# A change to a kernel

A Trainium2 kernel in raw Bass. Each change is traced through the code before it is run; then its result is given, and at the end why.

## The inputs

From the reference program:

~~~python
kernel_name = 'mk_seq_preln_d1_jaxref_r8_8a84ef'
~~~

The reference program's inputs, by name, type and shape:

~~~text
L0_attn_x: float32 [8, 512, 128]
L0_attn_W_qkv: float32 [384, 128]
L0_attn_b_qkv: float32 [384]
L0_attn_W_proj: float32 [128, 128]
L0_attn_b_proj: float32 [128]
L0_ffn_Wg: float32 [128, 8]
L0_ffn_alpha: float32 [8]
L0_ffn_ln_w: float32 [8, 128]
L0_ffn_ln_b: float32 [8, 128]
L0_ffn_fc1_w: float32 [8, 128, 512]
L0_ffn_fc1_b: float32 [8, 512]
L0_ffn_fc2_w: float32 [8, 512, 128]
L0_ffn_fc2_b: float32 [8, 128]
~~~

## The kernel

This version passes the check below.

~~~python
from contextlib import ExitStack
import numpy as np
import concourse.bass as bass
from concourse import mybir
F32, F32R, BF16, U32 = mybir.dt.float32, mybir.dt.float32r, mybir.dt.bfloat16, mybir.dt.uint32
ALU = mybir.AluOpType
ACT = mybir.ActivationFunctionType
AX = mybir.AxisListType
P = 128
EPS = 1e-5
NEG = -3.0e38
PARTS = 3
Q_PRODUCTS = ((0, 3, 0, 0), (3, 2, 1, 0), (5, 1, 2, 0))
K_PRODUCTS = ((0, 3, 0, 1), (3, 2, 0, 1), (5, 1, 0, 1))
MAX_ROW = 96
K1, K2 = MAX_ROW, MAX_ROW + PARTS
HPG = 4
UNIT = tuple((blocks, tuple(range(h, h + n))) for blocks, n in ((4, 1), (3, 1), (2, 2), (1, 4))
             for h in range(0, HPG, n))
UNITS = len(UNIT)
ROW_END = tuple(max(u for u in range(UNITS) if UNIT[u][0] == blocks) for blocks in (4, 3, 2, 1))
LAG = 2
PV_LAG = 5
SLOTS = 6
P_RING = 12
H_RING = 4
GATE_RING = 4
def build(nc, x, wqT, wkT, wvT, bq, bk, bv, wpT, bp, wg, alpha, lnwT, lnbT, w1, b1T, w2, b2, out):
    B, T, C = x.shape
    E, F = w1.shape[0], w1.shape[2]
    D = 8
    H = C // D
    NT = T // P
    NG = H // HPG
    G = B * NG
    NK = F // P
    SCALE = float(D) ** -0.5
    extra = {}
    def at(g, u, *stage):
        extra.setdefault((g, u), []).append(stage)
    for b in range(1, B):
        g = NG * (b - 1)
        at(g, 0, "ln_stats", b)
        at(g, 2, "ln_apply", b)
        at(g, 5, "xnT", b)
        at(g, 7, "q", b)
        for i, (dg, u) in enumerate(((0, 8), (0, 9), (0, 10), (1, 0))):
            at(g + dg, u, "split", b, 0, i)
        at(g + 1, 1, "stack", b, 0)
        at(g + 1, 2, "k", b)
        for i, u in enumerate((4, 5, 6, 8)):
            at(g + 1, u, "split", b, 1, i)
        at(g + 1, 9, "stack", b, 1)
        at(g + 2, 7, "v", b)
    for g in range(G):
        at(g + 1, 2, "maxT", g)
        at(g + 1, 3, "max_parts", g)
        at(g + LAG + 1, PV_LAG, "pv_out", g)
        at(g + LAG + 1, 8, "oT", g)
        if g % NG == NG - 1:
            b = g // NG
            at(g + LAG, 0, "residual", b)
            at(g + LAG + 1, 10, "onT", b)
            at(g + LAG + 2, 3, "proj", b)
    at(3, 9, "hidden_bias")
    for e in range(E):
        at(5 + e, 7, "scale_w1", e)
    ROUTE = ("r_stats1", "r_xf", "r_z", "xfT", "zT", "gate", "r_top", "r_comb", "combT", "fc2_bias")
    for i, r in enumerate(ROUTE):
        at(17 + i, 10, r, 0)
    schedule = [("ln_stats", 0), ("ln_apply", 0), ("xnT", 0), ("q", 0)]
    schedule += [("split", 0, 0, i) for i in range(4)] + [("stack", 0, 0), ("k", 0)]
    schedule += [("split", 0, 1, i) for i in range(4)] + [("stack", 0, 1), ("init_v",), ("v", 0), ("init_stacks",)]
    for g in range(G + LAG + 3):
        for u in range(UNITS):
            n = g * UNITS + u
            if g < G:
                schedule.append(("pass1", n))
            if 0 <= g - LAG < G:
                schedule.append(("pass2", n - LAG * UNITS))
            pg, pu = divmod(n - LAG * UNITS - PV_LAG, UNITS)
            if 0 <= pg < G and pu in ROW_END:
                schedule.append(("pv", pg, ROW_END.index(pu)))
            schedule += extra.pop((g, u), [])
    assert not extra
    ahead = {0: (0,), 1: (1,), 2: (2,), 3: (3, 4), 4: (5,), 5: (6, 7), 6: (8,), 7: (9,)}
    schedule += [("split_w", 0), ("split_w", 1)]
    for i in range(B * E + 2):
        if i < B * E:
            schedule.append(("fc1", i))
            if i + 2 < E:
                schedule.append(("split_w", i + 2))
        if 0 < i <= B * E:
            schedule.append(("fc2", i - 1))
            b, e = divmod(i - 1, E)
            if b + 1 < B:
                schedule += [(ROUTE[r], b + 1) for r in ahead[e]]
        if i >= E + 1 and (i - 1) % E == 0:
            schedule.append(("outT", (i - 1) // E - 1))
    MISC = ("xnT", "q", "k", "v", "maxT", "oT", "onT", "proj", "hidden_bias",
            "xfT", "zT", "gate", "combT", "fc2_bias", "outT")
    misc_no = {}
    for s in schedule:
        if s[0] in MISC:
            misc_no[s] = len(misc_no)
    fills = [s for s in schedule if s[0] in ("pass1", "pass2")]
    slot_no = {s: i for i, s in enumerate(fills)}
    split_no = {}
    for s in schedule:
        if s[0] == "split":
            split_no[s] = len(split_no)
    with ExitStack() as ctx:
        def sb(name, shape, dt=F32, life=ctx):
            return life.enter_context(nc.sbuf_tensor(name, shape, dt))
        def sem(name):
            return ctx.enter_context(nc.semaphore(name))
        slots = ctx.enter_context(nc.psum_tensor("slots", [P, SLOTS, 512], F32))
        acc_bank = ctx.enter_context(nc.psum_tensor("acc_bank", [P, 512], F32))
        misc = ctx.enter_context(nc.psum_tensor("misc", [P, 512], F32))
        ident = sb("ident", [P, P])
        ident_b = sb("ident_b", [P, P], BF16)
        causal = sb("causal", [P, HPG, P], BF16)
        minus_half = sb("minus_half", [P, NT])
        expert_idi = sb("expert_idi", [P, NT, E], mybir.dt.int32)
        expert_ids = sb("expert_ids", [P, NT, E])
        wqkv_s = sb("wqkv_s", [P, 3, P])
        bqk_s = sb("bqk_s", [P, 2])
        bv_s = sb("bv_s", [P, P])
        wp_s = sb("wp_s", [P, P])
        bp_s = sb("bp_s", [P, P])
        wg_s = sb("wg_s", [P, E])
        alpha_s = sb("alpha_s", [P, E])
        lnw_s = sb("lnw_s", [P, E])
        lnb_s = sb("lnb_s", [P, E])
        b1_s = sb("b1_s", [P, E * NK])
        b2_s = sb("b2_s", [E, C])
        w1_s = sb("w1_s", [P, E, F])
        w2_s = sb("w2_s", [P, E, NK * C])
        xt = sb("xt", [P, B * NT, C])
        stats = sb("stats", [P, NT, 6])
        mean_var = sb("mean_var", [P, NT, 2])
        var_eps = sb("var_eps", [P, NT])
        rstd = sb("rstd", [P, NT])
        xf = sb("xf", [P, NT, C])
        z = sb("z", [P, NT, C])
        xfT = sb("xfT", [P, T])
        zT_hi = sb("zT_hi", [P, 2, T], F32R)
        zT_lo = sb("zT_lo", [P, 2, T], F32R)
        gate_in = sb("gate_in", [P, NT, E])
        top = sb("top", [P, NT, E])
        top_at = sb("top_at", [P, NT, E], U32)
        top_atf = sb("top_atf", [P, NT, 2])
        diff = sb("diff", [P, NT])
        second = sb("second", [P, NT])
        denom = sb("denom", [P, NT])
        gates = sb("gates", [P, NT, 2])
        pick = sb("pick", [P, 2, NT, E])
        comb = sb("comb", [P, 2, NT, E])
        combT = sb("combT", [E, T])
        sumT = sb("sumT", [P, 2, T])
        comb_dram = nc.dram_tensor("comb_dram", [B, E, T], F32, kind="Internal").ap()
        with ExitStack() as attention:
            def sb_a(name, shape, dt=F32):
                return sb(name, shape, dt, attention)
            stack = [[sb_a(f"stack_{'qk'[i]}{j}", [P, H, T], BF16) for j in range(2)] for i in range(2)]
            v1 = sb_a("v1", [P, 2, NT, H, 32])
            probs = sb_a("probs", [P, P_RING, 512])
            xn = sb_a("xn", [P, NT, C])
            xnT = sb_a("xnT", [P, T])
            qk32 = sb_a("qk32", [P, 2, T])
            parts = sb_a("parts", [P, 2, PARTS, T], BF16)
            row_max = sb_a("row_max", [P, 2, HPG, NT])
            mx32 = sb_a("mx32", [NT * HPG, 2, P])
            mx_rest = sb_a("mx_rest", [NT * HPG, P])
            mx_parts = sb_a("mx_parts", [NT * HPG, 2, PARTS, P], BF16)
            oT = sb_a("oT", [P, 2, T])
            inv_sum = sb_a("inv_sum", [P, NT, HPG])
            on = sb_a("on", [P, NT, C])
            onT = sb_a("onT", [P, T])
        w_parts = [[sb(f"w{i + 1}_{'hi' if not j else 'lo'}", [P, E, F], F32R) for j in range(2)] for i in range(2)]
        hidden = sb("hidden", [P, H_RING, T])
        hidden_hi = sb("hidden_hi", [P, 2, NK, T], F32R)
        hidden_lo = sb("hidden_lo", [P, 2, NK, T], F32R)
        gate_rows = sb("gate_rows", [P, GATE_RING, T])
        scaled = sb("scaled", [P, 2, T])
        s_x = [sem(f"s_x{b}") for b in range(B)]
        s_wqkv, s_wp, s_w1, s_w2, s_small = (sem(n) for n in ("s_wqkv", "s_wp", "s_w1", "s_w2", "s_small"))
        s_pool = sem("s_pool")
        s_ident = sem("s_ident")
        s_vinit = sem("s_vinit")
        s_zero, s_zero1 = sem("s_zero"), sem("s_zero1")
        s_ln = sem("s_ln")
        s_var = sem("s_var")
        s_rstd = sem("s_rstd")
        s_xn, s_xf, s_z = sem("s_xn"), sem("s_xf"), sem("s_z")
        s_fill = sem("s_fill")
        s_free = sem("s_free")
        s_split = sem("s_split")
        s_stack = [[sem(f"s_stack_{'qk'[i]}{j}") for j in range(2)] for i in range(2)]
        s_pass1, s_max = sem("s_pass1"), sem("s_max")
        s_pass2, s_exp = sem("s_pass2"), sem("s_exp")
        s_cut, s_pv = sem("s_cut"), sem("s_pv")
        s_mpart = sem("s_mpart")
        s_mrow = [sem(f"s_mrow{j}") for j in range(2)]
        s_pvout = sem("s_pvout")
        s_inv = sem("s_inv")
        s_resid = sem("s_resid")
        s_w1s = sem("s_w1s")
        s_diff, s_second, s_comb = sem("s_diff"), sem("s_second"), sem("s_comb")
        s_whi, s_wlo = sem("s_whi"), sem("s_wlo")
        s_zhi = sem("s_zhi")
        s_combst = sem("s_combst")
        s_gate = [sem(f"s_gate{j}") for j in range(GATE_RING)]
        s_h, s_gelu = sem("s_h"), sem("s_gelu")
        s_hhi, s_hlo = sem("s_hhi"), sem("s_hlo")
        s_y, s_scaled, s_sum = sem("s_y"), sem("s_scaled"), sem("s_sum")
        s_done = sem("s_done")
        s_out = sem("s_out")
        def wait(eng, semaphore, value):
            if value > 0:
                eng.wait_ge(semaphore, value)
        def unit_of(n):
            g, u = divmod(n, UNITS)
            blocks, heads = UNIT[u]
            return g, u, blocks * P, heads
        def columns(n, slot):
            _, _, w, heads = unit_of(n)
            return slots[:, slot, 0:len(heads) * w].rearrange("p (h w) -> p h w", w=w)
        def probs_of(n):
            _, _, w, heads = unit_of(n)
            return probs[:, n % P_RING, 0:len(heads) * w].rearrange("p (h w) -> p h w", w=w)
        def wait_slot(eng, stage):
            i = slot_no[stage]
            if i >= SLOTS:
                kind, n = fills[i - SLOTS]
                wait(eng, s_max if kind == "pass1" else s_exp, n + 1)
            return i % SLOTS
        def wait_filled(eng, stage):
            wait(eng, s_fill, misc_no[stage] + 1)
        block = ctx.enter_context(nc.Block())
        def walk(handlers):
            for s in schedule:
                if s[0] in handlers:
                    handlers[s[0]](*s[1:])
        @block.sync
        def _(sp):
            def load_x(b):
                sp.dma_start(xt[:, NT * b:NT * b + NT, :],
                             x[b].rearrange("(n p) c -> p n c", p=P)).then_inc(s_x[b], 16)
            load_x(0)
            for i, w in enumerate((wqT, wkT, wvT)):
                sp.dma_start(wqkv_s[:, i, :], w).then_inc(s_wqkv, 16)
            for i, v in enumerate((bq, bk)):
                sp.dma_start(bqk_s[:, i:i + 1], v.rearrange("(p a) -> p a", a=1)).then_inc(s_wqkv, 16)
            sp.dma_start(bv_s[:, :], bv.rearrange("(a c) -> a c", a=1).broadcast_to([P, C])).then_inc(s_wqkv, 16)
            load_x(1)
            sp.dma_start(wp_s[:, :], wpT).then_inc(s_wp, 16)
            sp.dma_start(bp_s[:, :], bp.rearrange("(a c) -> a c", a=1).broadcast_to([P, C])).then_inc(s_wp, 16)
            sp.dma_start(w1_s[:, :, :], w1.rearrange("e h f -> h e f")).then_inc(s_w1, 16)
            sp.dma_start(lnw_s[:, :], lnwT).then_inc(s_small, 16)
            sp.dma_start(lnb_s[:, :], lnbT).then_inc(s_small, 16)
            sp.dma_start(b1_s[:, :], b1T).then_inc(s_small, 16)
            sp.dma_start(wg_s[:, :], wg).then_inc(s_small, 16)
            sp.dma_start(b2_s[:, :], b2).then_inc(s_small, 16)
            sp.dma_start(alpha_s[:, :], alpha.rearrange("(a c) -> a c", a=1).broadcast_to([P, E])).then_inc(s_small, 16)
            def stack_up(b, i):
                wait(sp, s_split, split_no[("split", b, i, 3)] + 1)
                wait(sp, (s_zero, s_zero1)[b % 2], 1)
                wait(sp, s_pass2, (b - 1) * NG * UNITS)
                for first, count, part, step in (Q_PRODUCTS, K_PRODUCTS)[i]:
                    for j in range(count):
                        r = (first + j) * D
                        sp.dma_start(stack[i][b % 2][r:r + D, :, :], parts[:, i, part + j * step, :])\
                          .then_inc(s_stack[i][b % 2], 16)
                if i == 1 and b == 0:
                    sp.dma_start(w2_s[:, :, :].rearrange("p e (k c) -> p (e k) c", c=C),
                                 w2.rearrange("e (k p) h -> p (e k) h", p=P)).then_inc(s_w2, 16)
                    for later in range(2, B):
                        load_x(later)
            def max_rows(g):
                b, hg = divmod(g, NG)
                wait(sp, s_mpart, 4 * (g + 1))
                for part in range(PARTS):
                    dst = stack[0][b % 2][MAX_ROW + part:MAX_ROW + part + 1, HPG * hg:HPG * hg + HPG, :]
                    sp.dma_start(dst, mx_parts[:, g % 2, part, :]).then_inc(s_mrow[g % 2], 16)
            def store_comb(b):
                wait(sp, s_free, misc_no[("combT", b)] + 1)
                sp.dma_start(comb_dram[b], combT[:, :]).then_inc(s_combst, 16)
            def load_gates(i):
                b, e = divmod(i, E)
                if i == 0:
                    wait(sp, s_pv, G * NT)
                    wait(sp, s_free, misc_no[("proj", B - 1)] + 1)
                if e == 0:
                    wait(sp, s_combst, 16 * (b + 1))
                wait(sp, s_scaled, i + 1 - GATE_RING)
                sp.dma_start(gate_rows[:, i % GATE_RING, :], comb_dram[b, e:e + 1, :].broadcast_to([P, T]))\
                  .then_inc(s_gate[i % GATE_RING], 16)
            def store(b):
                wait(sp, s_done, b + 1)
                sp.dma_start(out[b].rearrange("(n p) c -> p n c", p=P),
                             xt[:, NT * b:NT * b + NT, :]).then_inc(s_out, 16)
            walk({"stack": stack_up, "max_parts": max_rows, "combT": store_comb, "fc1": load_gates, "outT": store})
            sp.wait_ge(s_out, 16 * B)
        @block.tensor
        def _(pe):
            def claim(stage):
                wait(pe, s_free, misc_no[stage])
            def transpose_tiles(stage, src):
                for n in range(NT):
                    mm = pe.transpose(misc[:, n * P:n * P + P], src[:, n, :], ident[:, :])
                mm.then_inc(s_fill, 1)
            def turn_xn(b):
                claim(("xnT", b))
                if b == 0:
                    pe.wait_ge(s_ident, 1)
                wait(pe, s_xn, b + 1)
                transpose_tiles(("xnT", b), xn)
            def project(b, i, name):
                claim((name, b))
                pe.wait_ge(s_wqkv, 16 * 6)
                pe.matmul(misc[:, :], wqkv_s[:, i, :], xnT[:, :], start=True, stop=True).then_inc(s_fill, 1)
            def project_v(b):
                claim(("v", b))
                for n in range(NT):
                    mm = pe.matmul(misc[:, n * P:n * P + P], xnT[:, n * P:n * P + P], wqkv_s[:, 2, :],
                                   start=True, stop=True)
                mm.then_inc(s_fill, 1)
            def pass1(n):
                g, u, w, heads = unit_of(n)
                b, hg = divmod(g, NG)
                slot = wait_slot(pe, ("pass1", n))
                if n % (NG * UNITS) == 0:
                    for i in range(2):
                        pe.wait_ge(s_stack[i][b % 2], 16 * 6 * (b // 2 + 1))
                cols = columns(n, slot)
                blk = w // P - 1
                q, k = stack[0][b % 2], stack[1][b % 2]
                pe.matmul(cols[:, :, w - P:w], ident_b[:, :], causal[:, 0:len(heads), :],
                          start=True, stop=False, skip_group_check=True)
                for i, h in enumerate(heads):
                    hh = HPG * hg + h
                    mm = pe.matmul(cols[:, i, :], q[0:K1, hh, blk * P:blk * P + P], k[0:K1, hh, 0:w],
                                   start=False, stop=True, skip_group_check=True)
                mm.then_inc(s_pass1, 1)
            def pass2(n):
                g, u, w, heads = unit_of(n)
                b, hg = divmod(g, NG)
                slot = wait_slot(pe, ("pass2", n))
                if u == 0:
                    pe.wait_ge(s_mrow[g % 2], 16 * PARTS * (g // 2 + 1))
                cols = columns(n, slot)
                blk = NT - w // P
                q, k = stack[0][b % 2], stack[1][b % 2]
                for i, h in enumerate(heads):
                    hh = HPG * hg + h
                    mm = pe.matmul(cols[:, i, :], k[0:K2, hh, blk * P:blk * P + P], q[0:K2, hh, blk * P:T],
                                   start=True, stop=True)
                mm.then_inc(s_pass2, 1)
            def pv(g, row):
                b, hg = divmod(g, NG)
                last = g * UNITS + ROW_END[row]
                wait(pe, s_cut, last + 1)
                if row == 0:
                    wait(pe, s_pvout, g)
                    wait(pe, s_free, misc_no[("v", b)] + 1)
                for h in range(HPG):
                    u = next(u for u in range(UNITS) if UNIT[u][0] == NT - row and h in UNIT[u][1])
                    p = probs_of(g * UNITS + u)[:, h - UNIT[u][1][0], :]
                    mm = pe.matmul(acc_bank[32 * h:32 * h + 32, row * P:T], v1[:, b % 2, row, HPG * hg + h, :],
                                   p, start=(row == 0), stop=(row == NT - 1), tile_position=(0, 32 * h))
                mm.then_inc(s_pv, 1)
            def turn_max(g):
                claim(("maxT", g))
                wait(pe, s_max, UNITS * (g + 1))
                pe.transpose(misc[0:NT * HPG, 0:P], row_max[:, g % 2, :, :].rearrange("p h n -> p (h n)"), ident[:, :]).then_inc(s_fill, 1)
            def turn_o(g):
                claim(("oT", g))
                wait(pe, s_pvout, g + 1)
                for n in range(NT):
                    mm = pe.transpose(misc[:, n * P:n * P + P], oT[:, g % 2, n * P:n * P + P], ident[:, :])
                mm.then_inc(s_fill, 1)
            def turn_on(b):
                claim(("onT", b))
                transpose_tiles(("onT", b), on)
            def project_out(b):
                claim(("proj", b))
                pe.wait_ge(s_wp, 32)
                for n in range(NT):
                    mm = pe.matmul(misc[:, n * P:n * P + P], onT[:, n * P:n * P + P], wp_s[:, :],
                                   start=True, stop=True)
                mm.then_inc(s_fill, 1)
            def hidden_bias():
                claim(("hidden_bias",))
                pe.wait_ge(s_w1, 16)
                pe.wait_ge(s_small, 16 * 6)
                for e in range(E):
                    for k in range(NK):
                        i = e * NK + k
                        mm = pe.matmul(misc[:, i:i + 1], w1_s[:, e, k * P:k * P + P], lnb_s[:, e:e + 1],
                                       start=True, stop=True)
                mm.then_inc(s_fill, 1)
            def turn_xf(b):
                claim(("xfT", b))
                wait(pe, s_xf, b + 1)
                transpose_tiles(("xfT", b), xf)
            def turn_z(b):
                claim(("zT", b))
                wait(pe, s_z, b + 1)
                transpose_tiles(("zT", b), z)
            def gate(b):
                claim(("gate", b))
                for n in range(NT):
                    mm = pe.matmul(misc[:, n * E:n * E + E], xfT[:, n * P:n * P + P], wg_s[:, :],
                                   start=True, stop=True)
                mm.then_inc(s_fill, 1)
            def turn_comb(b):
                claim(("combT", b))
                wait(pe, s_comb, b + 1)
                for n in range(NT):
                    mm = pe.transpose(misc[0:E, n * P:n * P + P], comb[:, b % 2, n, :], ident[:, :])
                mm.then_inc(s_fill, 1)
            def fc2_bias(b):
                claim(("fc2_bias", b))
                pe.matmul(misc[:, :], b2_s[:, :], combT[:, :], start=True, stop=True).then_inc(s_fill, 1)
            def three_passes(dst, w_hi, w_lo, m_hi, m_lo, first, last):
                pe.matmul(dst, w_hi, m_hi, start=first, stop=False)
                pe.matmul(dst, w_hi, m_lo, start=False, stop=False)
                return pe.matmul(dst, w_lo, m_hi, start=False, stop=last)
            def fc1(i):
                b, e = divmod(i, E)
                if i == 0:
                    wait(pe, s_exp, G * UNITS)
                if b == 0:
                    wait(pe, s_wlo, 2 * e + 2)
                if e == 0:
                    wait(pe, s_free, misc_no[("zT", b)] + 1)
                w_hi, w_lo = w_parts[0]
                for k in range(NK):
                    j = i * NK + k
                    wait(pe, s_gelu, j + 1 - SLOTS)
                    three_passes(slots[:, j % SLOTS, :], w_hi[:, e, k * P:k * P + P], w_lo[:, e, k * P:k * P + P],
                                 zT_hi[:, b % 2, :], zT_lo[:, b % 2, :], True, True).then_inc(s_h, 1)
            def fc2(i):
                e = i % E
                if i == 0:
                    wait(pe, s_pvout, G)
                wait(pe, s_scaled, i)
                w_hi, w_lo = w_parts[1]
                for k in range(NK):
                    wait(pe, s_hlo, NK * i + k + 1)
                    mm = three_passes(acc_bank[:, :], w_hi[:, e, k * C:k * C + C], w_lo[:, e, k * C:k * C + C],
                                      hidden_hi[:, i % 2, k, :], hidden_lo[:, i % 2, k, :], k == 0, k == NK - 1)
                mm.then_inc(s_y, 1)
            def turn_out(b):
                claim(("outT", b))
                wait(pe, s_sum, E * (b + 1))
                for n in range(NT):
                    mm = pe.transpose(misc[:, n * P:n * P + P], sumT[:, b % 2, n * P:n * P + P], ident[:, :])
                mm.then_inc(s_fill, 1)
            walk({"xnT": turn_xn, "q": lambda b: project(b, 0, "q"), "k": lambda b: project(b, 1, "k"),
                  "v": project_v, "pass1": pass1, "pass2": pass2, "pv": pv, "maxT": turn_max, "oT": turn_o,
                  "onT": turn_on, "proj": project_out, "hidden_bias": hidden_bias, "xfT": turn_xf,
                  "zT": turn_z, "gate": gate, "combT": turn_comb, "fc2_bias": fc2_bias, "fc1": fc1, "fc2": fc2,
                  "outT": turn_out})
        @block.scalar
        def _(act):
            def copy_misc(stage, dst):
                wait_filled(act, stage)
                act.activation(dst, misc[:, :], ACT.Copy).then_inc(s_free, 1)
            def turn_xn(b):
                copy_misc(("xnT", b), xnT[:, :])
            def biased(b, i, name):
                wait_filled(act, (name, b))
                if b > 0:
                    wait(act, s_split, split_no[("split", b - 1, i, 3)] + 1)
                act.activation(qk32[:, i, :], misc[:, :], ACT.Identity, bias=bqk_s[:, i:i + 1]).then_inc(s_free, 1)
            def split(b, i, step):
                if step == 0 and b > 0:
                    act.wait_ge(s_stack[i][(b - 1) % 2], 16 * 6 * ((b - 1) // 2 + 1))
                if step == 0:
                    wait(act, s_free, misc_no[(("q", b), ("k", b))[i]] + 1)
                if step % 2 == 0:
                    wait(act, s_split, split_no[("split", b, i, step)])
                    act.activation(parts[:, i, step // 2, :], qk32[:, i, :], ACT.Copy).then_inc(s_split, 1)
            def pass2(n):
                slot = slot_no[("pass2", n)] % SLOTS
                wait(act, s_pass2, n + 1)
                if n >= P_RING:
                    old_g, old_u = divmod(n - P_RING, UNITS)
                    row = next(r for r in range(NT) if old_u <= ROW_END[r])
                    wait(act, s_pv, NT * old_g + row + 1)
                act.activation(probs_of(n), columns(n, slot), ACT.Exp, scale=SCALE).then_inc(s_exp, 1)
            def pv_out(g):
                wait(act, s_pv, NT * (g + 1))
                if g >= 2:
                    wait(act, s_fill, misc_no[("oT", g - 2)] + 1)
                act.activation(oT[:, g % 2, :], acc_bank[:, :], ACT.Copy).then_inc(s_pvout, 1)
            def second_gate(b):
                wait(act, s_diff, b + 1)
                act.activation(second[:, :], diff[:, :], ACT.Exp).then_inc(s_second, 1)
            def split_w(e):
                if e == 0:
                    wait(act, s_pass2, G * UNITS)
                    act.wait_ge(s_w2, 16)
                wait(act, s_w1s, e + 1)
                act.activation(w_parts[0][0][:, e, :], w1_s[:, e, :], ACT.Copy).then_inc(s_whi, 1)
                act.activation(w_parts[1][0][:, e, :], w2_s[:, e, :], ACT.Copy).then_inc(s_whi, 1)
            def turn_z(b):
                wait_filled(act, ("zT", b))
                if b >= 2:
                    wait(act, s_h, NK * E * (b - 1))
                act.activation(zT_hi[:, b % 2, :], misc[:, :], ACT.Copy).then_inc(s_zhi, 1)
            def fc1(i):
                b, e = divmod(i, E)
                if i == 0:
                    wait(act, s_pv, G * NT)
                wait(act, s_y, i - 1)
                for k in range(NK):
                    j = i * NK + k
                    wait(act, s_h, j + 1)
                    wait(act, s_hlo, j + 1 - H_RING)
                    if k % 2 == 0:
                        act.activation(hidden_hi[:, i % 2, k, :], slots[:, j % SLOTS, :], ACT.Gelu_apprx_tanh,
                                       bias=b1_s[:, e * NK + k:e * NK + k + 1])
                    act.activation(hidden[:, j % H_RING, :], slots[:, j % SLOTS, :], ACT.Gelu_apprx_tanh,
                                   bias=b1_s[:, e * NK + k:e * NK + k + 1]).then_inc(s_gelu, 1)
            def turn_comb(b):
                wait_filled(act, ("combT", b))
                wait(act, s_combst, 16 * b)
                act.activation(combT[:, :], misc[0:E, :], ACT.Copy).then_inc(s_free, 1)
            walk({"xnT": turn_xn, "q": lambda b: biased(b, 0, "q"), "k": lambda b: biased(b, 1, "k"),
                  "split": split, "pass2": pass2, "pv_out": pv_out, "onT": lambda b: copy_misc(("onT", b), onT[:, :]),
                  "xfT": lambda b: copy_misc(("xfT", b), xfT[:, :]),
                  "zT": turn_z, "split_w": split_w,
                  "r_top": second_gate, "combT": turn_comb, "fc1": fc1})
        @block.vector
        def _(dve):
            chain = [0]
            def link(ins):
                ins.then_inc(s_ln, 1)
                chain[0] += 1
                dve.wait_ge(s_ln, chain[0])
            minus_ones = float(np.array([0xBF80BF80], np.uint32).view(np.float32)[0])
            for i in range(2):
                dve.memset(stack[i][0][0:MAX_ROW, :, :].bitcast(F32), 0.0)
            dve.memset(stack[1][0][MAX_ROW:K2, :, :].bitcast(F32), minus_ones).then_inc(s_zero, 1)
            variance_no = [0]
            def variance(src):
                for n in range(NT):
                    last = dve.bn_stats(stats[:, n, :], src[:, n, :])
                link(last)
                for n in range(NT):
                    last = dve.bn_aggr(mean_var[:, n, :], stats[:, n, :])
                link(last)
                dve.tensor_scalar(var_eps[:, :], mean_var[:, :, 1], EPS, None, ALU.add).then_inc(s_var, 1)
                variance_no[0] += 1
            def normalise(dst, src):
                wait(dve, s_rstd, variance_no[0])
                for n in range(NT):
                    last = dve.tensor_scalar(dst[:, n, :], src[:, n, :], mean_var[:, n, 0:1], rstd[:, n:n + 1],
                                             ALU.subtract, ALU.mult)
                return last
            def ln_stats(b):
                dve.wait_ge(s_x[b], 16)
                variance(xt[:, NT * b:NT * b + NT, :])
            def ln_apply(b):
                if b > 0:
                    wait_filled(dve, ("xnT", b - 1))
                normalise(xn, xt[:, NT * b:NT * b + NT, :]).then_inc(s_xn, 1)
            def put_v(b):
                wait_filled(dve, ("v", b))
                if b == 0:
                    dve.wait_ge(s_vinit, 1)
                wait(dve, s_pv, (b - 1) * NG * NT)
                dve.tensor_tensor(v1[:, b % 2, :, :, 0:D],
                                  misc[:, :].rearrange("p (n h d) -> p n h d", h=H, d=D),
                                  bv_s[:, :].rearrange("p (a h d) -> p a h d", a=1, h=H)
                                  .broadcast_to([P, NT, H, D]), ALU.add).then_inc(s_free, 1)
            def pass1(n):
                g, u, w, heads = unit_of(n)
                slot = slot_no[("pass1", n)] % SLOTS
                wait(dve, s_pass1, n + 1)
                dve.tensor_reduce(row_max[:, g % 2, heads[0]:heads[-1] + 1, w // P - 1], columns(n, slot), AX.X, ALU.max)\
                   .then_inc(s_max, 1)
            def turn_max(g):
                wait_filled(dve, ("maxT", g))
                if g >= 2:
                    wait(dve, s_mpart, 4 * (g - 1))
                dve.tensor_copy(mx32[:, g % 2, :], misc[0:NT * HPG, 0:P]).then_inc(s_free, 1)
            def turn_o(g):
                b, hg = divmod(g, NG)
                wait_filled(dve, ("oT", g))
                o = misc[:, :].rearrange("p (n h d) -> p n h d", h=HPG, d=32)
                dve.reciprocal(inv_sum[:, :, :], o[:, :, :, D]).then_inc(s_inv, 1)
                dve.wait_ge(s_inv, g + 1)
                if hg == 0 and b > 0:
                    wait_filled(dve, ("onT", b - 1))
                dst = on[:, :, HPG * D * hg:HPG * D * (hg + 1)].rearrange("p n (h d) -> p n h d", d=D)
                scale = inv_sum[:, :, :].rearrange("p n (h a) -> p n h a", a=1).broadcast_to([P, NT, HPG, D])
                dve.tensor_tensor(dst, o[:, :, :, 0:D], scale, ALU.mult).then_inc(s_free, 1)
            def project_out(b):
                wait_filled(dve, ("proj", b))
                wait(dve, s_resid, b + 1)
                tile = xt[:, NT * b:NT * b + NT, :]
                dve.tensor_tensor(tile, misc[:, :].rearrange("p (n c) -> p n c", c=C), tile, ALU.add)\
                   .then_inc(s_free, 1)
            def hidden_bias():
                wait_filled(dve, ("hidden_bias",))
                dve.tensor_tensor(b1_s[:, :], misc[:, 0:E * NK], b1_s[:, :], ALU.add).then_inc(s_free, 1)
            def stats1(b):
                wait(dve, s_free, misc_no[("proj", b)] + 1)
                variance(xt[:, NT * b:NT * b + NT, :])
            def make_xf(b):
                if b > 0:
                    wait_filled(dve, ("xfT", b - 1))
                normalise(xf, xt[:, NT * b:NT * b + NT, :]).then_inc(s_xf, 1)
                dve.wait_ge(s_xf, b + 1)
                variance(xf)
            def make_z(b):
                if b > 0:
                    wait_filled(dve, ("zT", b - 1))
                normalise(z, xf).then_inc(s_z, 1)
            def gate(b):
                wait_filled(dve, ("gate", b))
                dve.tensor_copy(gate_in[:, :, :], misc[:, 0:NT * E].rearrange("p (n e) -> p n e", e=E))\
                   .then_inc(s_free, 1)
            def top_two(b):
                wait(dve, s_free, misc_no[("gate", b)] + 1)
                for n in range(NT):
                    last = dve.max(top[:, n, :], gate_in[:, n, :])
                link(last)
                for n in range(NT):
                    last = dve.max_index(top_at[:, n, :], top[:, n, :], gate_in[:, n, :])
                link(last)
                wait(dve, s_second, b)
                dve.tensor_tensor(diff[:, :], top[:, :, 1], top[:, :, 0], ALU.subtract).then_inc(s_diff, 1)
                link(dve.tensor_copy(top_atf[:, :, :], top_at[:, :, 0:2]))
                for j in range(2):
                    last = dve.tensor_tensor(pick[:, j, :, :], expert_ids[:, :, :],
                                             top_atf[:, :, j:j + 1].broadcast_to([P, NT, E]), ALU.is_equal)
                link(last)
            def combine(b):
                wait(dve, s_second, b + 1)
                link(dve.tensor_scalar(denom[:, :], second[:, :], 1.0, None, ALU.add))
                link(dve.reciprocal(gates[:, :, 0], denom[:, :]))
                link(dve.tensor_tensor(gates[:, :, 1], gates[:, :, 0], second[:, :], ALU.mult))
                for j in range(2):
                    last = dve.tensor_tensor(pick[:, j, :, :], pick[:, j, :, :],
                                             gates[:, :, j:j + 1].broadcast_to([P, NT, E]), ALU.mult)
                link(last)
                link(dve.tensor_tensor(pick[:, 0, :, :], pick[:, 0, :, :], pick[:, 1, :, :], ALU.add))
                dve.tensor_tensor(comb[:, b % 2, :, :], pick[:, 0, :, :],
                                  alpha_s[:, :].rearrange("p (a e) -> p a e", a=1).broadcast_to([P, NT, E]),
                                  ALU.mult).then_inc(s_comb, 1)
            def turn_z(b):
                wait(dve, s_zhi, b + 1)
                dve.tensor_tensor(zT_lo[:, b % 2, :], misc[:, :], zT_hi[:, b % 2, :].bitcast(F32), ALU.subtract)\
                   .then_inc(s_free, 1)
            def fc2_bias(b):
                wait_filled(dve, ("fc2_bias", b))
                dve.tensor_copy(sumT[:, b % 2, :], misc[:, :]).then_inc(s_free, 1)
            def fc1(i):
                wait(dve, s_y, i - 1)
                for k in range(NK):
                    j = i * NK + k
                    wait(dve, s_gelu, j + 1)
                    if k % 2 == 1:
                        dve.tensor_copy(hidden_hi[:, i % 2, k, :], hidden[:, j % H_RING, :]).then_inc(s_hhi, 1)
                        dve.wait_ge(s_hhi, (j + 1) // 2)
                    dve.tensor_tensor(hidden_lo[:, i % 2, k, :], hidden[:, j % H_RING, :],
                                      hidden_hi[:, i % 2, k, :].bitcast(F32), ALU.subtract).then_inc(s_hlo, 1)
            def fc2(i):
                wait(dve, s_y, i + 1)
                dve.wait_ge(s_gate[i % GATE_RING], 16 * (i // GATE_RING + 1))
                wait(dve, s_sum, i - 1)
                dve.tensor_tensor(scaled[:, i % 2, :], acc_bank[:, :], gate_rows[:, i % GATE_RING, :], ALU.mult)\
                   .then_inc(s_scaled, 1)
            def turn_out(b):
                wait_filled(dve, ("outT", b))
                tile = xt[:, NT * b:NT * b + NT, :]
                dve.tensor_tensor(tile, misc[:, :].rearrange("p (n c) -> p n c", c=C), tile, ALU.add)\
                   .then_inc(s_done, 1)
                dve.sem_inc(s_free, 1)
            walk({"ln_stats": ln_stats, "ln_apply": ln_apply, "v": put_v, "pass1": pass1, "maxT": turn_max,
                  "oT": turn_o, "proj": project_out, "hidden_bias": hidden_bias, "r_stats1": stats1,
                  "r_xf": make_xf, "r_z": make_z, "gate": gate, "r_top": top_two, "r_comb": combine,
                  "zT": turn_z, "fc2_bias": fc2_bias, "fc1": fc1, "fc2": fc2, "outT": turn_out})
        @block.gpsimd
        def _(pool):
            steps = [0]
            def link(ins):
                ins.then_inc(s_pool, 1)
                steps[0] += 1
                pool.wait_ge(s_pool, steps[0])
            link(pool.memset(minus_half[:, :], -0.5))
            link(pool.memset(ident[:, :], 0.0))
            link(pool.affine_select(out=ident[:, :], in_=ident[:, :], compare_op=ALU.not_equal, fill=1.0,
                                    base=0, pattern=[[-1, P]], channel_multiplier=1))
            link(pool.tensor_copy(ident_b[:, :], ident[:, :]))
            link(pool.memset(causal[:, :, :], 0.0))
            pool.affine_select(out=causal[:, :, :], in_=causal[:, :, :], compare_op=ALU.is_ge, fill=NEG,
                               base=0, pattern=[[0, HPG], [-1, P]], channel_multiplier=1).then_inc(s_ident, 1)
            variance_no = [0]
            def rsqrt(*_):
                variance_no[0] += 1
                wait(pool, s_var, variance_no[0])
                pool.tensor_tensor(rstd[:, :], var_eps[:, :], minus_half[:, :], ALU.pow).then_inc(s_rstd, 1)
            def init_v(*_):
                link(pool.memset(v1[:, :, :, :, :].rearrange("p i n h d -> p (i n h) d"), 0.0))
                pool.memset(v1[:, :, :, :, D:D + 1].rearrange("p i n h d -> p (i n h) d"), 1.0).then_inc(s_vinit, 1)
                pool.wait_ge(s_vinit, 1)
            def init_stacks(*_):
                minus_ones = float(np.array([0xBF80BF80], np.uint32).view(np.float32)[0])
                for i in range(2):
                    link(pool.memset(stack[i][1][0:MAX_ROW, :, :].bitcast(F32), 0.0))
                pool.memset(stack[1][1][MAX_ROW:K2, :, :].bitcast(F32), minus_ones).then_inc(s_zero1, 1)
                pool.wait_ge(s_zero1, 1)
                link(pool.iota(expert_idi[:, :, :], pattern=[[0, NT], [1, E]], base=0, channel_multiplier=0))
                link(pool.tensor_copy(expert_ids[:, :, :], expert_idi[:, :, :]))
            def split(b, i, step):
                if step % 2 == 1:
                    wait(pool, s_split, split_no[("split", b, i, step)])
                    dst = qk32[:, i, :] if step == 1 else parts[:, i, 2, :]
                    pool.tensor_tensor(dst, qk32[:, i, :], parts[:, i, step // 2, :], ALU.subtract)\
                        .then_inc(s_split, 1)
            def pass2(n):
                g, u, w, heads = unit_of(n)
                wait(pool, s_exp, n + 1)
                diag = probs_of(n)[:, :, 0:P]
                pool.affine_select(out=diag, in_=diag, compare_op=ALU.is_ge, fill=0.0, base=0,
                                   pattern=[[0, len(heads)], [1, P]], channel_multiplier=-1).then_inc(s_cut, 1)
            def max_parts(g):
                j = g % 2
                wait(pool, s_free, misc_no[("maxT", g)] + 1)
                if g >= 2:
                    pool.wait_ge(s_mrow[j], 16 * PARTS * (g // 2))
                source, part = mx32[:, j, :], mx_parts[:, j, :, :]
                for step in range(4):
                    if step == 0:
                        ins = pool.tensor_copy(part[:, 0, :], source)
                    elif step == 1:
                        ins = pool.tensor_tensor(mx_rest[:, :], source, part[:, 0, :], ALU.subtract)
                    elif step == 2:
                        ins = pool.tensor_copy(part[:, 1, :], mx_rest[:, :])
                    else:
                        ins = pool.tensor_tensor(part[:, 2, :], mx_rest[:, :], part[:, 1, :], ALU.subtract)
                    ins.then_inc(s_mpart, 1)
                    pool.wait_ge(s_mpart, 4 * g + step + 1)
            def residual(b):
                wait(pool, s_xn, b + 1)
                pool.wait_ge(s_wp, 32)
                tile = xt[:, NT * b:NT * b + NT, :]
                pool.tensor_tensor(tile, tile, bp_s[:, :].rearrange("p (a c) -> p a c", a=1)
                                   .broadcast_to([P, NT, C]), ALU.add).then_inc(s_resid, 1)
            def scale_w1(e):
                wait(pool, s_free, misc_no[("hidden_bias",)] + 1)
                pool.tensor_scalar(w1_s[:, e, :], w1_s[:, e, :], lnw_s[:, e:e + 1], None, ALU.mult)\
                    .then_inc(s_w1s, 1)
            def split_w(e):
                for i, w in enumerate((w1_s, w2_s)):
                    wait(pool, s_whi, 2 * e + i + 1)
                    pool.tensor_tensor(w_parts[i][1][:, e, :], w[:, e, :], w_parts[i][0][:, e, :].bitcast(F32),
                                       ALU.subtract).then_inc(s_wlo, 1)
            def fc2(i):
                b = i // E
                if i % E == 0:
                    wait(pool, s_free, misc_no[("fc2_bias", b)] + 1)
                wait(pool, s_scaled, i + 1)
                wait(pool, s_sum, i)
                pool.tensor_tensor(sumT[:, b % 2, :], sumT[:, b % 2, :], scaled[:, i % 2, :], ALU.add)\
                    .then_inc(s_sum, 1)
            walk({"split_w": split_w, "fc2": fc2, "ln_stats": rsqrt, "r_stats1": rsqrt, "r_xf": rsqrt, "init_v": init_v,
                  "init_stacks": init_stacks, "split": split, "pass2": pass2, "max_parts": max_parts,
                  "residual": residual, "scale_w1": scale_w1})
NAMES = ("x", "wqT", "wkT", "wvT", "bq", "bk", "bv", "wpT", "bp", "wg", "alpha", "lnwT", "lnbT",
         "w1", "b1T", "w2", "b2")
def kernel(L0_attn_x, L0_attn_W_qkv, L0_attn_b_qkv, L0_attn_W_proj, L0_attn_b_proj, L0_ffn_Wg, L0_ffn_alpha,
           L0_ffn_ln_w, L0_ffn_ln_b, L0_ffn_fc1_w, L0_ffn_fc1_b, L0_ffn_fc2_w, L0_ffn_fc2_b):
    import numpy as _np
    import concourse.bacc as _bacc
    from concourse import mybir as _mybir
    from concourse.bass_utils import run_bass_kernel_spmd as _run
    w_qkv, b_qkv = _np.asarray(L0_attn_W_qkv), _np.asarray(L0_attn_b_qkv)
    C = w_qkv.shape[1]
    E, F = _np.shape(L0_ffn_fc1_b)
    b1 = _np.asarray(L0_ffn_fc1_b).reshape(E, F // C, C).transpose(2, 0, 1).reshape(C, E * (F // C))
    wq, wk = (w_qkv[i * C:i * C + C].reshape(16, C // 16, C).transpose(1, 0, 2).reshape(C, C) for i in range(2))
    bq, bk = (b_qkv[i * C:i * C + C].reshape(16, C // 16).T.reshape(C) for i in range(2))
    values = (
        L0_attn_x, wq.T, wk.T, w_qkv[2 * C:3 * C].T, bq, bk, b_qkv[2 * C:3 * C],
        _np.asarray(L0_attn_W_proj).T, L0_attn_b_proj, L0_ffn_Wg, L0_ffn_alpha,
        _np.asarray(L0_ffn_ln_w).T, _np.asarray(L0_ffn_ln_b).T, L0_ffn_fc1_w, b1, L0_ffn_fc2_w, L0_ffn_fc2_b,
    )
    nc = _bacc.Bacc("TRN2", target_bir_lowering=False, num_devices=1)
    arrays, args = {}, []
    for name, value in zip(NAMES, values):
        a = _np.ascontiguousarray(value)
        arrays[f"in_{name}"] = a
        args.append(nc.dram_tensor(f"in_{name}", a.shape, _mybir.dt.from_np(a.dtype), kind="ExternalInput").ap())
    out = nc.dram_tensor("out", arrays["in_x"].shape, _mybir.dt.float32, kind="ExternalOutput").ap()
    build(nc, *args, out)
    r = _run(nc, [arrays], core_ids=[0])
    return r.results[0]["out"]
~~~

## The check

Each version is built for the chip and then run in the instruction-level simulator with its race detector on. The run must end, and the outputs must be finite and agree with the reference within bounds. A version can fail by a data race, a semaphore race, a deadlock, NaN or inf, wrong values, a read of memory that it has not written, or a refusal by the build. The simulator fills memory that was never written with NaN and refuses most reads of bytes that still belong to an earlier tile.

## Change 1, to the kernel above

~~~diff
--- before.py
+++ after.py
@@ -54,51 +54,66 @@
         at(g + 2, 7, "v", b)
     for g in range(G):
         at(g + 1, 2, "maxT", g)
-        at(g + 1, 3, "max_parts", g)
-        at(g + LAG + 1, PV_LAG, "pv_out", g)
+        at(g + 1, 4, "max_parts", g)
+        at(g + LAG + 1, PV_LAG + 1, "pv_out", g)
         at(g + LAG + 1, 8, "oT", g)
         if g % NG == NG - 1:
             b = g // NG
             at(g + LAG, 0, "residual", b)
             at(g + LAG + 1, 10, "onT", b)
-            at(g + LAG + 2, 3, "proj", b)
-    at(3, 9, "hidden_bias")
+            at(g + LAG + 2, 1, "proj", b)
+    at(7, 5, "hidden_bias")
     for e in range(E):
-        at(5 + e, 7, "scale_w1", e)
+        at(8 + e, 7, "scale_w1", e)
     ROUTE = ("r_stats1", "r_xf", "r_z", "xfT", "zT", "gate", "r_top", "r_comb", "combT", "fc2_bias")
     for i, r in enumerate(ROUTE):
         at(17 + i, 10, r, 0)
-    schedule = [("ln_stats", 0), ("ln_apply", 0), ("xnT", 0), ("q", 0)]
-    schedule += [("split", 0, 0, i) for i in range(4)] + [("stack", 0, 0), ("k", 0)]
-    schedule += [("split", 0, 1, i) for i in range(4)] + [("stack", 0, 1), ("init_v",), ("v", 0), ("init_stacks",)]
+    MISC = ("xnT", "q", "k", "v", "maxT", "oT", "onT", "proj", "hidden_bias",
+            "xfT", "zT", "gate", "combT", "fc2_bias", "outT")
+    schedule, unread = [], []
+    def read_misc():
+        while unread:
+            schedule.append(("read", unread.pop()))
+    def add(*stages):
+        for s in stages:
+            if s[0] in MISC:
+                read_misc()
+                unread.append(s)
+            schedule.append(s)
+    add(("ln_stats", 0), ("ln_apply", 0), ("xnT", 0), ("q", 0), ("k", 0))
+    read_misc()
+    for step in range(4):
+        add(("split", 0, 0, step), ("split", 0, 1, step))
+    add(("stack", 0, 0), ("stack", 0, 1), ("init_v",), ("v", 0), ("init_stacks",))
     for g in range(G + LAG + 3):
         for u in range(UNITS):
             n = g * UNITS + u
             if g < G:
-                schedule.append(("pass1", n))
+                add(("pass1", n))
             if 0 <= g - LAG < G:
-                schedule.append(("pass2", n - LAG * UNITS))
+                add(("pass2", n - LAG * UNITS))
             pg, pu = divmod(n - LAG * UNITS - PV_LAG, UNITS)
             if 0 <= pg < G and pu in ROW_END:
-                schedule.append(("pv", pg, ROW_END.index(pu)))
-            schedule += extra.pop((g, u), [])
+                add(("pv", pg, ROW_END.index(pu)))
+            read_misc()
+            add(*extra.pop((g, u), []))
     assert not extra
-    ahead = {0: (0,), 1: (1,), 2: (2,), 3: (3, 4), 4: (5,), 5: (6, 7), 6: (8,), 7: (9,)}
-    schedule += [("split_w", 0), ("split_w", 1)]
+    ahead = ("r_stats1", "r_xf"), ("r_z",), ("xfT",), ("zT", "gate"), ("r_top",), ("r_comb",), ("combT",), ("fc2_bias",)
+    add(("split_w", 0), ("split_w", 1))
     for i in range(B * E + 2):
         if i < B * E:
-            schedule.append(("fc1", i))
+            add(("fc1", i))
             if i + 2 < E:
-                schedule.append(("split_w", i + 2))
+                add(("split_w", i + 2))
+        read_misc()
         if 0 < i <= B * E:
-            schedule.append(("fc2", i - 1))
+            add(("fc2", i - 1))
             b, e = divmod(i - 1, E)
             if b + 1 < B:
-                schedule += [(ROUTE[r], b + 1) for r in ahead[e]]
+                add(*((r, b + 1) for r in ahead[e]))
         if i >= E + 1 and (i - 1) % E == 0:
-            schedule.append(("outT", (i - 1) // E - 1))
-    MISC = ("xnT", "q", "k", "v", "maxT", "oT", "onT", "proj", "hidden_bias",
-            "xfT", "zT", "gate", "combT", "fc2_bias", "outT")
+            add(("outT", (i - 1) // E - 1))
+    read_misc()
     misc_no = {}
     for s in schedule:
         if s[0] in MISC:
@@ -238,8 +253,12 @@
         def wait_filled(eng, stage):
             wait(eng, s_fill, misc_no[stage] + 1)
         block = ctx.enter_context(nc.Block())
-        def walk(handlers):
+        def walk(handlers, fills_misc=False):
             for s in schedule:
+                if s[0] == "read" and not fills_misc:
+                    s = s[1]
+                elif s[0] in MISC and not fills_misc:
+                    continue
                 if s[0] in handlers:
                     handlers[s[0]](*s[1:])
         @block.sync
@@ -462,7 +481,7 @@
                   "v": project_v, "pass1": pass1, "pass2": pass2, "pv": pv, "maxT": turn_max, "oT": turn_o,
                   "onT": turn_on, "proj": project_out, "hidden_bias": hidden_bias, "xfT": turn_xf,
                   "zT": turn_z, "gate": gate, "combT": turn_comb, "fc2_bias": fc2_bias, "fc1": fc1, "fc2": fc2,
-                  "outT": turn_out})
+                  "outT": turn_out}, fills_misc=True)
         @block.scalar
         def _(act):
             def copy_misc(stage, dst):
~~~

### Trace

1. The diff, hunk by hunk.
 - Positions: `max_parts` u 3→4, `pv_out` u 5→6, `proj` u 3→1, `hidden_bias` (3,9)→(7,5), `scale_w1` 5+e→8+e.
 - Schedule building: `MISC` moves up. `add` emits a misc stage (the fill) and defers a `("read", stage)` entry until `read_misc`. The bank is `misc`; the semaphores are `s_fill` and `s_free`.
 - Prologue: q and k are projected together, and their splits interleave (`qk32`, `parts`, `s_split`). The read of `("v", 0)` falls after pass1(0).
 - Main loop: `read_misc()` runs after pass1/pass2/pv of each unit, before the extras.
 - Tail: `ahead` is regrouped, and `read_misc()` is called after `fc1`/`split_w` and before `fc2`.
 - `walk`: PE acts on the misc entry itself (`fills_misc=True`). ACT, DVE, Pool and SP act on the "read" entry.

2. Constants. `UNIT` has 4+4+2+1 = 11 entries and `ROW_END` = (3, 7, 9, 10). `w2_s` and the transposes give C = 128, H = 16, NG = 4. `misc` with T columns gives T = 512, NT = 4. E = 8, because `ahead` has eight entries indexed by e. `assert not extra` with `at(17 + 9, 10, ...)` needs G+LAG+3 > 26, so G ≥ 22 and B ≥ 6.

3. Can two misc stages be unread at once? `add` calls `read_misc()` before appending any misc stage, so `unread` never exceeds one entry. Fill and read orders agree, so `claim`'s `wait(pe, s_free, misc_no[stage])` still means that every earlier fill has been read (for `outT`, whose `s_free` comes from a `sem_inc`, only that its read has been issued). Closed.

4. Prologue: does the interleaved `s_split` chain still hold? `split_no` runs (q,0)=0, (k,0)=1, (q,1)=2, (k,1)=3, up to (k,3)=7. ACT's (k,0) waits for 1, Pool's (q,1) for 2, Pool's (k,1) for 3, ACT's (q,2) for 4, Pool's (q,3) for 6. Each waits on exactly its predecessors. `stack_up(0,0)` waits for 7 and `stack_up(0,1)` for 8. Both `qk32` halves are written before (q,0), since ACT reads q and k first. For b=1, `biased` waits for 7 or 8, which matches. Closed.

5. `("v", 0)`: PE fills, then issues pass1(0). DVE runs pass1(0), then `put_v(0)`. pass1(0) needs only the stacks and `s_zero`, so DVE is not stuck. `pv` waits `misc_no[("v", b)] + 1` on `s_free`, which orders the v1 write. Closed.

6. Main loop, max path. `maxT` is filled at (g+1,2) and read at (g+1,3). `max_parts` at (g+1,4) waits on `s_free`, and SP's copy waits on `s_mpart`. pass2 of that group starts at (g+2,0). At (g+1,2), `k` precedes `maxT`, so `add(maxT)` reads k first. `split(b,1,0)` at u 4 therefore follows the k read on ACT. Closed.

7. PV path. `pv` row 3 falls at n = (pg+3)·11 + 4, and `pv_out` is at u 6 of the same g. The next group's row 0 is at (pg+3,8) and waits on `s_pvout`. `oT` is filled at u 8 and read at u 9. `onT` is filled at u 10 after its `claim` covers oT's `s_free`, so `on` is complete. `onT` is read at (4b+7,0), and `proj` at (4b+7,1) claims after that. `residual` sits at (4b+5,0), earlier on Pool. Closed.

8. `hidden_bias` at (7,5) is read at (7,6). `scale_w1(0)` at (8,7) waits for that `s_free`. The last, (15,7), precedes the split_w stages. Route stages at (18,10), (22,10) and (26,10) come after `onT` in their lists; gate and fc2_bias force the onT read first. For batch 0, `combT` is filled at (25,10) and read at (26,0), so SP's `store_comb(0)` is issued before the tail. Closed.

9. Tail, early route. For b'=0, iteration 1 puts `r_stats1(1)`, `r_xf(1)` after fc2(0). DVE's variance raises `s_var`, Pool answers with `s_rstd`, and DVE normalises. Pool's earlier fc2(0) needs `s_scaled` 1, which DVE raised before. Iteration 2 has `r_z`, iteration 3 fills xfT, and iteration 4 reads it after fc1(4). Then zT and gate follow; adding gate forces the zT read, and DVE reaches that read after fc2(3), whose `s_y` PE has already raised. Gate is read in iteration 5 before `r_top`. These close.

10. Tail, `combT`. Its slot in `ahead` is e = 6, so `("combT", 1)` is added in iteration i = 7, after fc2(6). Does anything read it in that iteration? The `outT` test needs (i-1)%8 == 0, and here (i-1)%8 = 6, so no. The entry stays in `unread`.

11. Iteration 8 starts with `add(("fc1", 8))`. fc1 is not in `MISC`, so `add` does not read. `i + 2 < E` is false. Only then does `read_misc()` append `("read", ("combT", 1))`. So `("fc1", 8)` precedes the combT read in every non-PE walk.

12. What does SP do with these? Its handlers are `"combT": store_comb` and `"fc1": load_gates`. At fc1(8), `b, e = divmod(8, 8)` = (1, 0), so `if e == 0: wait(sp, s_combst, 16 * (b + 1))` waits for 32. The only increment of `s_combst` is in `store_comb`: `sp.dma_start(comb_dram[b], combT[:, :]).then_inc(s_combst, 16)`. Batch 0 gave 16. The second 16 comes from `store_comb(1)`, which sits behind this wait in SP's own instruction stream. Can SP pass the wait? The Trainium skill says that a DMA's semaphore wait happens on the issuing sequencer before dispatch; SP's program therefore stops there.

13. Could another engine release it? No other line raises `s_combst`. In the old schedule `ahead` gave `6: (8,)`, so combT was handled by SP in iteration 7, before fc1(8). The deferred read has reversed the two.

14. How far do the others run? PE fills combT(1) and issues fc1(8). ACT copies combT(1), needing `s_combst` ≥ 16, which holds. DVE's fc2(8) waits `s_gate[0]` for 16·3 = 48, which only `load_gates(8)` can supply. It never comes, so PE's later fc2 waits on `s_scaled` and the chain stops. `s_done` and `s_out` are never completed.

15. Remaining places. `fc2_bias(1)` is added in iteration 8 after the combT read and read in iteration 9 before fc2(8), while Pool's fc2(8) waits for it: that would close. The attention overlays still wait on `s_pass2`, `s_pv` and proj's `s_free`. No race is seen that precedes the stall.

16. Weighing. The prologue and main loop order their accesses, and batch 0's experts proceed. At the first fc1 of batch 1, SP waits for 32 on `s_combst`, whose missing increment it would issue itself afterwards. This is certain on every schedule, since B ≥ 6. The forecast is a deadlock.

Verdict before the run: it deadlocks (chance of passing: 2 in 100).

### Result

The version deadlocked.

~~~text
DeadlockException: Deadlock detected!
simulate(): machine quiescent with 5 timeline(s) still parked — deadlock:
  Core 0: SP waits for an instruction of its own.
  Core 0: SP is stuck at I-362 (EventSemaphore, just before kernel.py:316): s_combst (Sem150) is 16 and must be >= 32. SP I-365 (DMACopy, kernel.py:307) would add 16, but comes 2 instructions after this wait, on the same engine; 6 more instructions would add to it.
  Core 0: ACT is stuck at I-7772 (EventSemaphore, just before kernel.py:543): s_y (Sem159) is 9 and must be >= 10. PE I-4291 (Matmult, kernel.py:448) would add 1, but comes 12 instructions after I-4276, where PE is stuck; 54 more instructions would add to it.
  Core 0: PL is stuck at I-12683 (EventSemaphore, just before kernel.py:790): s_scaled (Sem160) is 8 and must be >= 9. DVE I-10059 (TensorTensor, kernel.py:696) would add 1, but comes 1 instruction after I-10058, where DVE is stuck; 55 more instructions would add to it.
  Core 0: PE is stuck at I-4276 (EventSemaphore, just before kernel.py:446): s_scaled (Sem160) is 8 and must be >= 9. DVE I-10059 (TensorTensor, kernel.py:696) would add 1, but comes 1 instruction after I-10058, where DVE is stuck; 55 more instructions would add to it.
  Core 0: DVE is stuck at I-10058 (EventSemaphore, just before kernel.py:696): s_gate0 (Sem151) is 32 and must be >= 48. SP I-363 (DMACopy, kernel.py:316) would add 16, but comes 1 instruction after I-362, where SP is stuck; 13 more instructions would add to it.
~~~

## Trying a fix

Steps 10 to 13 found this: SP is stuck at `s_combst` 16, needing 32, in `load_gates(8)`, while its own `store_comb(1)` follows. DVE's `s_gate0` 32 of 48 matches step 14. The deferred combT read must precede each batch's first `fc1`; all later batch boundaries need it too.

~~~diff
--- before.py
+++ after.py
@@ -103,4 +103,6 @@
     for i in range(B * E + 2):
         if i < B * E:
+            if i % E == 0:
+                read_misc()
             add(("fc1", i))
             if i + 2 < E:
~~~

`store_comb(b)` now precedes `load_gates(b * E)` on SP, so the missing 16 is issued first. ACT reads combT before the batch's first `fc1`, as in the passing kernel; its fill needs only earlier experts. All other reads stay deferred, and counts follow the unchanged fill order. The risk is a race or wait in later batches that the stall hid, such as `outT` against `xfT`; tracing those finds their waits in order. Chance of passing: 88 in 100.

The patched version passed the check.

The run confirms the simulated order on SP; no chip ran it. The wait for the store remains, and the store now comes first. The patch adds more order than needed: only SP's pair had to be turned, while ACT also reads combT before the batch's first `fc1`, so the deferral of that read is given up at each batch boundary. At i = 0 the added `read_misc()` finds `unread` empty.

## Why change 1 failed

The deciding rule comes from code and message: SP cannot pass a wait whose missing increment it issues later. In the first kernel "combT" ran in iteration 7, ahead of fc1(8), which kept the same wait safe. The Trainium skill lists unsatisfiable semaphore waits as a cause of hangs, so a chip would hang too (not run).

The trace in hindsight. The forecast was right. Steps 11 and 12 decided it, and step 14's chain matches the message. Step 2's bound of at least 6 batches agrees too: one store pending and 6 more after it, plus batch 0's, make 8. Step 7's place for the onT read, (4b+7,0), does not hold for batches 4 and 5, where gate and fc2_bias force that read earlier, as step 8 says; the forecast does not rest on it.

To carry over. When a schedule change defers one stage's handler, list for each engine the pairs of its own handlers in which one waits for a count that only the other can complete. Check wherever the change has moved one past the other, batch boundaries included, that the increments the wait needs still precede it in that engine's own stream.
